# A change to a kernel

A Trainium2 kernel in raw Bass. Each change is traced through the code before it is run; then its result is given, and at the end why.

## The inputs

From the reference program:

~~~python
kernel_name = 'mk_conv_attn_hybrid_d2_conv_nchw128_a54a5c'
~~~

The reference program's inputs, by name, type and shape:

~~~text
x: float32 [8, 128, 64, 64]
L0_conv_pos_proj_w: float32 [128, 128]
L0_conv_local_w: float32 [128, 1, 3, 3]
L0_conv_W_in: float32 [4, 128, 648]
L0_conv_conv_w: float32 [4, 4, 384]
L0_conv_A_log: float32 [4, 8]
L0_conv_dt_bias: float32 [4, 8]
L0_conv_Dp: float32 [4, 8]
L0_conv_norm_w: float32 [4, 256]
L0_conv_W_out: float32 [4, 256, 128]
L0_conv_se_w1: float32 [5, 2]
L0_conv_se_b1: float32 [2]
L0_conv_se_w2: float32 [2, 5]
L0_conv_se_b2: float32 [5]
L0_conv_proj_w: float32 [128, 640]
L0_conv_gn_gamma: float32 [128]
L0_conv_gn_beta: float32 [128]
L1_attn_Wq: float32 [128, 128]
L1_attn_bq: float32 [128]
L1_attn_Wk: float32 [128, 128]
L1_attn_bk: float32 [128]
L1_attn_Wv: float32 [128, 128]
L1_attn_bv: float32 [128]
L1_ffn_router_w: float32 [128, 8]
L1_ffn_router_b: float32 [8]
L1_ffn_expert_w: float32 [8, 128, 128]
L1_ffn_expert_b: float32 [8, 128]
~~~

## The kernel

This version passes the check below. Parts that the changes do not touch are left out, as marked.

~~~python
from contextlib import ExitStack
import numpy as np
import concourse.bass as bass
from concourse import mybir
F32 = mybir.dt.float32
BF16 = mybir.dt.bfloat16
ALU = mybir.AluOpType
ACT = mybir.ActivationFunctionType
AX = mybir.AxisListType
P = 128
NB = 8
HW = 64
L = HW * HW
NBR = 4
DIN, DS, NH, HD = 256, 64, 8, 32
TAPS = 4
XT = 3
Q = 128
UT = 2 * Q
ROWS = UT // HW
NG = L // UT
BG = 2
BU = BG * NBR
ROWF = HW + 6
HEAD = 4
NE = 8
TT = 512
# ... lines 28 to 33 stand in the diff
LOG1P = [0.9999999991556807, -0.499999794913725, 0.33332497543045325, -0.24986496454167328, 0.19885820254416264,
         -0.16087622903223123, 0.12377995638908859, -0.0818804061299571, 0.041006571120306035,
         -0.013187825375511738, 0.0019866963583891365]
def hybrid_kernel(nc, a):
    with ExitStack() as ctx:
        def sb(name, shape, dt=F32):
            return ctx.enter_context(nc.sbuf_tensor(name, shape, dt))
        def sem(name):
            return ctx.enter_context(nc.semaphore(name))
        ident = sb("ident", [P, P])
        upto = sb("upto", [P, P])
        after = sb("after", [P, P])
# ... lines 46 to 49 left out
        sel = sb("sel", [96, 32], BF16)
        ident_b = sb("ident_b", [P, P], BF16)
        never = sb("never", [P, P], BF16)
        nsel = sb("nsel", [96, 32], BF16)
        small = sb("small", [P, 256])
        w_in = sb("w_in", [P, NBR, 648])
        conv_w = sb("conv_w", [P, NBR, XT, TAPS])
# ... lines 57 to 73 left out
        def par(name):
            return small[:, at[name][0]:at[name][1]]
# ... lines 76 to 80 left out
        pre = [sb(f"pre{i}", [P, XT, 3 + UT]) for i in range(2)]
# ... lines 82 to 84 left out
        xbc = [arena[:, i * XT * UT:(i + 1) * XT * UT].rearrange("c (t n) -> c t n", t=XT) for i in range(2, 4)]
        bt = [arena[:, 3072 + i * UT:3072 + (i + 1) * UT] for i in range(2)]
        xtok = [sb(f"xtok{i}", [P, XT, P]) for i in range(2)]
        ebuf = sb("ebuf", [P, NH, P])
        gm = [sb(f"gm{i}", [P, P]) for i in range(2)]
        mix = [sb(f"mix{i}", [P, NH, P]) for i in range(2)]
        xd = [sb(f"xd{i}", [P, 2, DIN]) for i in range(2)]
        dx = [sb(f"dx{i}", [P, DIN]) for i in range(2)]
        state = [sb(f"state{i}", [P, 2, DIN]) for i in range(NBR)]
        hd = [arena[:, 3584 + i * UT:3584 + (i + 1) * UT] for i in range(2)]
# ... lines 95 to 97 left out
        y4 = [sb(f"y4{i}", [P, 2, DIN]) for i in range(2)]
# ... lines 99 to 101 left out
        rs = sb("rs", [P, 2])
        mhalf = sb("mhalf", [P, 2])
        epsy = sb("epsy", [P, 2])
        tz = sb("tz", [P, 2, DIN])
        zg = [sb(f"zg{i}", [P, 2, DIN]) for i in range(2)]
        y5 = sb("y5", [P, 2, DIN])
# ... lines 108 to 112 left out
        ec = [sb(f"ec{i}", [P, 3, GC]) for i in range(2)]
        wd = [sb(f"wd{i}", [P, 2 * NBR, 2, NH]) for i in range(2)]
        cum = [sb(f"cum{i}", [96, UT], BF16) for i in range(2)]
# ... lines 116 to 134 left out
        C = slice(DS, P)
# ... lines 136 to 138 left out
        pz = bank("pz")
        pd = bank("pd", 2)
        py = bank("py")
        pt = bank("pt")
# ... lines 143 to 151 left out
        poly_step, part_step, past_kept, tap_step, y1_ready, y3_ready = (sem(n) for n in
# ... lines 153 to 155 left out
        se_ready, gn_step, group_mm, group_rsqrt, affine_ready, gelu_ready = (sem(n) for n in
            ("se_ready", "gn_step", "group_mm", "group_rsqrt", "affine_ready", "gelu_ready"))
        x1_ready, kv_step, logits_mm, logits_step, gate_step, gates_exp = (sem(n) for n in
            ("x1_ready", "kv_step", "logits_mm", "logits_step", "gate_step", "gates_exp"))
        gates_ready, gates_turned, gates_copied = (sem(n) for n in
# ... lines 161 to 168 stand in the diff
            ("mean_mm", "var_mm", "kv_mm", "q_mm", "expert_mm", "comb_mm"))
        dt_exp, cum_exp, pre_copied, conv_tanh_ready, bt_ready, xtok_ready = (sem(n) for n in
            ("dt_exp", "cum_exp", "pre_copied", "conv_tanh_ready", "bt_ready", "xtok_ready"))
        gm_ready, ebuf_ready, squared, tz_ready, yts_ready, branch_copied = (sem(n) for n in
# ... lines 173 to 184 stand in the diff
            for guard in guards:
                eng.sem_inc(guard, HEAD)
# ... lines 187 to 229 left out
        def _(pool):
# ... lines 231 to 237 left out
            def stage(b, g, i, p):
                pieces = scan_rows(i, ust[p][i][:].rearrange("c (r s) -> c r s", r=ROWS))
                for k, (rows, dst) in enumerate(pieces):
                    ins = pool.tensor_copy(dst, order(i, interior, g)[:, rows, :])
                ins.then_inc(staged, 1)
            with pool.Fori(0, NB) as b:
                pool.wait_ge(xp_ready, b + 1)
                pool.tensor_tensor(sv[:], epsy[:], epsy[:], ALU.mult).then_inc(image_begun, 1)
                for i in range(NBR):
# ... lines 247 to 251 left out
                    ins.then_inc(staged, 1)
                pool.wait_ge(cum_exp, HEAD + b * (NG + 1) + 1)
                pool.tensor_tensor(wd[0][:, :, 1, :], ec[0][:, 1, :].rearrange("c (u h) -> c u h", h=NH),
                                       wd[0][:, :, 0, :], ALU.mult).then_inc(wd_ready, 1)
                def y34(n, m, j, k):
                    pool.wait_ge(y2_ready, HEAD + m + 1)
                    pool.wait_ge(y4_ready, HEAD + m)
                    pool.tensor_tensor(y3[:], y2[:], dx[j][:], ALU.add).then_inc(y3_ready, 1)
                    pool.wait_ge(y3_ready, m + 1)
                    pool.wait_ge(zg_ready, HEAD + n + 1)
                    pool.wait_ge(y5_ready, HEAD + n - 1)
                    pool.tensor_tensor(y4[k % 2][:, j, :], y3[:], zg[k % 2][:, j, :], ALU.mult).then_inc(y4_ready, 1)
                def norm_factor(n):
                    pool.wait_ge(squared, HEAD + 2 * n + 2)
                    pool.wait_ge(y5_ready, HEAD + n)
                    pool.tensor_tensor(sv[:], ss[:], epsy[:], ALU.add).then_inc(sv_ready, 1)
                    pool.wait_ge(sv_ready, n + 1)
# ... lines 269 to 309 stand in the diff
                pool.tensor_tensor(gst[:, 8:9], gst[:, 7:8], mhalf[:, 0:1], ALU.pow).then_inc(group_rsqrt, 1)
# ... lines 311 to 317 stand in the diff
            mm(pyt[:, 0:HW], pos_w[DS:P, :], pos_t[DS:P, :], start=True, stop=True).then_inc(pos_mm, 1)
            pe.wait_ge(selectors_made, 1)
            def project_steps(p):
                for j in range(2):
                    for i in range(NBR):
                        o = XS + (j * NBR + i) * NH
# ... lines 324 to 326 left out
            def sum_decays(p):
                for q, w in enumerate((upto, after, ones)):
                    mm(px[:, XS + GC * (q + 1):XS + GC * (q + 2)], w[:], lna[:], start=True, stop=True,
                       skip_group_check=True)
                for j in range(2):
                    rows = lna3[:, j, :]
                    ins = mm(px[0:96, 2 * UT + j * Q:2 * UT + (j + 1) * Q], rows, upto[:], start=True, stop=True,
                             skip_group_check=True)
                ins.then_inc(cum_mm, 1)
            def project_x(i, p):
                for t in range(XT):
                    ins = mm(px[:, t * UT:(t + 1) * UT], w_in[:, i, DIN + t * P:DIN + (t + 1) * P], ust[p][i][:],
                             start=True, stop=True, skip_group_check=True)
                ins.then_inc(x_mm, 1)
            with pe.Fori(0, NB) as b:
                pe.wait_ge(xp_ready, b + 1)
                pe.wait_ge(staged, HEAD + (b * (NG + 1) + 1) * NBR)
                project_steps(0)
                pe.wait_ge(lna_ready, HEAD + b * (NG + 1) + 1)
                sum_decays(0)
# ... lines 347 to 383 stand in the diff
                        if j == 0:
                            pe.wait_ge(pre_copied, HEAD + x + k + 2)
                        mm(px[C, XS:XS + DIN], xtok[j][:, 2, 0:DS], xd[j][:, 1, :], start=True, stop=True,
# ... lines 387 to 395 stand in the diff
                        mm(py[:, DIN:2 * DIN], xbc[k % 2][C, 2, j * Q:(j + 1) * Q], state[k % NBR][C, j, :],
                               start=True, stop=True, skip_group_check=True).then_inc(y_mm, 1)
# ... lines 398 to 412 left out
                    def project_out(i, n, last):
                        pe.wait_ge(yts_ready, HEAD + n + 1)
                        pe.wait_ge(zg_ready, HEAD + (n + 1 if last else n + 2))
                        for t in range(2):
                            ins = mm(pz[:, 0:UT], w_out[:, i, t, :], yts[:, t, :], start=(t == 0), stop=(t == 1),
                                     skip_group_check=True)
                        ins.then_inc(out_mm, 1)
# ... lines 420 to 459 stand in the diff
                pe.wait_ge(sums_dve, b * 2 + 2)
                mm(pt[:, 0:5], ones[:], sums[:, 0:5], start=True, stop=True).then_inc(desc_mm, 1)
# ... lines 462 to 508 left out
                for s in range(L // P):
                    ins = mm(pz[:, s * NE:(s + 1) * NE], brf[1][:, s * P:(s + 1) * P], router[:], start=True, stop=True,
                             skip_group_check=True)
# ... lines 512 to 520 left out
                with pe.Fori(0, L // (2 * P)) as s2:
# ... lines 522 to 530 left out
                    for h in range(2):
# ... lines 532 to 536 left out
                        for x_ in range(NE):
                            ins = mm(o, mix[h][:, x_, :], ident[:], start=False, stop=(x_ == NE - 1))
                        ins.then_inc(comb_mm, 1)
        @block.scalar
        def _(act):
# ... lines 542 to 548 stand in the diff
            af(never[:], after[:], ACT.Copy, scale=NEVER)
            af(nsel[:], selbase[:], ACT.Copy, scale=-1.0).then_inc(selectors_made, 1)
            af(par("A"), par("A"), ACT.Exp).then_inc(a_step, 1)
            def step_sizes(q):
                act.wait_ge(dtx_ready, HEAD + q + 1)
                act.wait_ge(lna_ready, HEAD + q)
                af(dte[:, 0, :], dtx[:], ACT.Relu)
                af(dte[:, 1, :], dtx[:], ACT.Abs).then_inc(abs_ready, 1)
                act.wait_ge(abs_ready, q + 1)
                af(dte[:, 2, :], dte[:, 1, :], ACT.Exp, scale=-1.0).then_inc(dt_exp, 1)
            def decay_factors(q, p):
# ... lines 560 to 567 stand in the diff
                af(o[:, :, 3:3 + UT], px[:, 0:XS].rearrange("c (t n) -> c t n", t=XT), ACT.Copy).then_inc(pre_copied, 1)
                act.wait_ge(pre_copied, HEAD + xn + 1)
                af(past[i][:], o[:, :, UT:UT + 3], ACT.Copy).then_inc(past_kept, 1)
            def conv_tanh(k, xn):
                act.wait_ge(acc_ready, HEAD + xn + 1)
                act.wait_ge(xbc_ready, HEAD + xn)
                af(th[:], acc[k % 2], ACT.Tanh).then_inc(conv_tanh_ready, 1)
            def copy_b(k, xn):
                act.wait_ge(xbc_ready, HEAD + xn + 1)
                af(bt[k % 2][C, :], xbc[k % 2][0:DS, 2, :], ACT.Copy).then_inc(bt_ready, 1)
            with act.Fori(0, NB) as b:
# ... lines 579 to 605 stand in the diff
                        act.wait_ge(squared, HEAD + m)
                        af(sqj[:], y4[k % 2][:, j, :], ACT.Square, scale=DIN ** -0.5, accum_out=ss[:, j:j + 1]).then_inc(squared, 1)
                    def copy_turned(n):
                        act.wait_ge(yt_mm, HEAD + n + 1)
                        act.wait_ge(out_mm, HEAD + n)
                        af(yts[:].rearrange("c t n -> c (t n)"), pyt[:], ACT.Copy).then_inc(yts_ready, 1)
                    def store_branch(i, n, g):
                        act.wait_ge(out_mm, HEAD + n + 1)
                        pieces = scan_rows(i, pz[:, 0:UT].rearrange("c (r s) -> c r s", r=ROWS))
# ... lines 615 to 649 stand in the diff
                act.wait_ge(local_ready, b + 1)
                af(brf[4], brf[4], ACT.Gelu_apprx_tanh, accum_out=sums[:, 0:1]).then_inc(sums_act, 1)
                for i in range(2):
                    af(brf[i], brf[i], ACT.Copy, accum_out=sums[:, i + 1:i + 2]).then_inc(sums_act, 1)
# ... lines 654 to 707 left out
                with act.Fori(0, L // (2 * P)) as s2:
                    e = act.snap(b * (L // P) + s2 * 2)
                    for h in range(2):
                        act.wait_ge(expert_mm, HEAD + e + h - 1)
                        af(xst[h], brf[1][:, bass.ds(s2 * (2 * P) + h * P, P)], ACT.Copy).then_inc(xst_ready, 1)
        @block.vector
# ... lines 714 to 720 stand in the diff
            dve.wait_ge(weights_in, 16 * len(loads))
            dve.wait_ge(pos_mm, 1)
            v.tensor_scalar(conv_w[:], conv_w[:], 0.5, None, ALU.mult)
# ... lines 724 to 732 left out
            def step_bias(q):
                dve.wait_ge(dt_mm, HEAD + q + 1)
                dve.wait_ge(dt_exp, HEAD + q)
                v.tensor_tensor(dtx[:].rearrange("c (j n) -> c j n", j=2),
                                    px[:, XS:XS + GC].rearrange("c (j n) -> c j n", j=2),
                                    par("dtb").unsqueeze(1).broadcast_to([P, 2, NBR * NH]), ALU.add).then_inc(dtx_ready, 1)
# ... lines 739 to 761 left out
            def split_sums(q, p):
                src = px[0:96, 2 * UT:3 * UT]
                base = q * 5
# ... lines 765 to 767 left out
                v.tensor_tensor(cr[:], src, cum[p][:], ALU.subtract).then_inc(part_step, 1)
                dve.wait_ge(part_step, base + 2)
                v.tensor_copy(cum[p][32:64, :], cr[32:64, :]).then_inc(part_step, 1)
                v.tensor_copy(cum[p][64:96, :], cr[64:96, :]).then_inc(part_step, 1)
                dve.wait_ge(part_step, base + 4)
# ... lines 773 to 794 stand in the diff
                dve.wait_ge(bt_ready, HEAD + xn - 1)
                v.scalar_tensor_tensor(xbc[k % 2].rearrange("c t n -> c (t n)"),
                                           th[:].rearrange("c t n -> c (t n)"), 1.0,
                                           acc[k % 2].rearrange("c t n -> c (t n)"), ALU.add, ALU.mult).then_inc(xbc_ready, 1)
            with dve.Fori(0, NB) as b:
# ... lines 800 to 803 left out
                v.tensor_tensor(interior[:, 0:HW, 0:HW], br[0][:], pos[:, 0, :].unsqueeze(2).broadcast_to([P, HW, HW]),
                                    ALU.add).then_inc(row_added, 1)
                dve.wait_ge(row_added, b + 1)
                v.tensor_tensor(interior[:, 0:HW, 0:HW], interior[:, 0:HW, 0:HW],
                                    pos[:, 1, :].unsqueeze(1).broadcast_to([P, HW, HW]), ALU.add).then_inc(xp_ready, 1)
# ... lines 809 to 822 stand in the diff
                        v.tensor_tensor(
                            xd[j][:].rearrange("c q (h d) -> c q h d", h=NH),
# ... lines 825 to 833 stand in the diff
                    def update_state(i, j, m):
                        dve.wait_ge(state_mm, HEAD + m + 1)
                        dve.wait_ge(hd_ready, HEAD + m + 1)
                        v.tensor_tensor(state[i][C, 1 - j, :], hd[j][C, :], px[C, XS:XS + DIN], ALU.add).then_inc(state_ready, 1)
                    def add_outputs(k, j, m):
                        p, i = k // NBR, k % NBR
                        ji = j * NBR + i
                        dve.wait_ge(y_mm, HEAD + m + 1)
                        dve.wait_ge(y2_ready, HEAD + m)
                        v.tensor_tensor(y1[:].rearrange("c (h d) -> c h d", h=NH),
                                            py[:, DIN:2 * DIN].rearrange("c (h d) -> c h d", h=NH),
                                            ec[p][:, 0, ji * NH:(ji + 1) * NH].unsqueeze(2).broadcast_to([P, NH, HD]),
                                            ALU.mult).then_inc(y1_ready, 1)
                        dve.wait_ge(y1_ready, m + 1)
                        dve.wait_ge(y3_ready, m)
                        v.tensor_tensor(y2[:], y1[:], py[:, 0:DIN], ALU.add).then_inc(y2_ready, 1)
# ... lines 850 to 890 stand in the diff
                    dve.wait_ge(local_step, b * 8 + r)
                    dy, dx_ = r // 3, r % 3
                    ins = v.scalar_tensor_tensor(br[4], xp[:, dy:dy + HW, dx_:dx_ + HW], local_w[:, r:r + 1], br[4],
                                                 ALU.mult, ALU.add)
# ... lines 895 to 1052 left out
def kernel(**inputs):
# ... lines 1054 to 1056 left out
    pre = "L0_conv_"
    w = {k: np.ascontiguousarray(v) for k, v in inputs.items()}
    half = P // 2
# ... lines 1060 to 1098 left out
~~~

## The check

Each version is built for the chip and then run in the instruction-level simulator with its race detector on. The run must end, and the outputs must be finite and agree with the reference within bounds. A version can fail by a data race, a semaphore race, a deadlock, NaN or inf, wrong values, a read of memory that it has not written, or a refusal by the build. The simulator fills memory that was never written with NaN and refuses most reads of bytes that still belong to an earlier tile.

## Change 1, to the kernel above

~~~diff
--- before.py
+++ after.py
@@ -28,6 +28,8 @@
 NT = L // TT
 NEVER = -1e30
 LN_EPS, GN_EPS = 1e-5, 1e-5
+CONVS = NG * NBR + 1
+AHEAD = 2 * NG * NBR + 1
 GC = 2 * NBR * NH
 SE_STEPS, GN_STEPS, GATE_STEPS = 7, 5, 19
 TROW = TT // HW
@@ -161,8 +163,8 @@
             ("gates_ready", "gates_turned", "gates_copied"))
         staged, wd_ready, dx_ready, hd_ready, y4_ready, rs_ready = (sem(n) for n in
             ("staged", "wd_ready", "dx_ready", "hd_ready", "y4_ready", "rs_ready"))
-        dt_mm, cum_mm, x_mm, turn_mm, pairs_mm, decay_mm = (sem(n) for n in
-            ("dt_mm", "cum_mm", "x_mm", "turn_mm", "pairs_mm", "decay_mm"))
+        dt_mm, cum_mm, x_mm, pairs_mm, decay_mm = (sem(n) for n in
+            ("dt_mm", "cum_mm", "x_mm", "pairs_mm", "decay_mm"))
         y_mm, state_mm, z_mm, yt_mm, out_mm, proj_mm = (sem(n) for n in
             ("y_mm", "state_mm", "z_mm", "yt_mm", "out_mm", "proj_mm"))
         mean_mm, var_mm, kv_mm, q_mm, expert_mm, comb_mm = (sem(n) for n in
@@ -173,12 +175,12 @@
             ("gm_ready", "ebuf_ready", "squared", "tz_ready", "yts_ready", "branch_copied"))
         proj_copied, squares_ready, rstd_ready, k_ready, q_ready, xst_ready = (sem(n) for n in
             ("proj_copied", "squares_ready", "rstd_ready", "k_ready", "q_ready", "xst_ready"))
-        ln_ready, = (sem(n) for n in
-            ("ln_ready",))
+        ln_ready, y5_ready = (sem(n) for n in
+            ("ln_ready", "y5_ready"))
         dtx_ready, lna_ready, cum_ready, acc_ready, xbc_ready, mix_ready = (sem(n) for n in
             ("dtx_ready", "lna_ready", "cum_ready", "acc_ready", "xbc_ready", "mix_ready"))
-        xd_ready, state_ready, y2_ready, zg_ready, y5_ready, fused_ready = (sem(n) for n in
-            ("xd_ready", "state_ready", "y2_ready", "zg_ready", "y5_ready", "fused_ready"))
+        xd_ready, state_ready, y2_ready, zg_ready, fused_ready = (sem(n) for n in
+            ("xd_ready", "state_ready", "y2_ready", "zg_ready", "fused_ready"))
         centered, normed, kv_summed, x2_ready, weighed, out_ready = (sem(n) for n in
             ("centered", "normed", "kv_summed", "x2_ready", "weighed", "out_ready"))
         def head_start(eng, guards):
@@ -269,41 +271,48 @@
                     pool.tensor_tensor(rs[:], sv[:], mhalf[:], ALU.pow).then_inc(rs_ready, 1)
                 with pool.Fori(0, NG // BG) as gg:
                     u, c = pool.snap(b * (NG * NBR) + gg * BU), pool.snap(b * (NG * NBR * 2) + gg * 2 * BU)
+                    a_ = pool.snap(b * AHEAD + gg * 2 * BU)
                     g17, g2 = pool.snap(b * (NG + 1) + gg * BG), pool.snap(gg * BG)
+                    def skip_term(j, m, t):
+                        pool.wait_ge(xtok_ready, HEAD + t + 1)
+                        pool.wait_ge(y4_ready, HEAD + m - 1)
+                        pool.tensor_tensor(
+                            dx[j][:].rearrange("c (h d) -> c h d", h=NH),
+                            xtok[j][:, 0:2, :].rearrange("c a (h d) -> c (a h) d", d=HD),
+                            par("Dp")[:, i * NH:(i + 1) * NH].unsqueeze(2).broadcast_to([P, NH, HD]),
+                            ALU.mult).then_inc(dx_ready, 1)
+                    def decay_state(j, m):
+                        pool.wait_ge(cum_exp, HEAD + g17 + p + 1)
+                        pool.wait_ge(state_ready, HEAD + (m - 1 if j == 0 else m))
+                        dec = ec[p][:, 2, (j * NBR + i) * NH:(j * NBR + i + 1) * NH]
+                        pool.tensor_tensor(
+                            hd[j].rearrange("c (h d) -> c h d", h=NH),
+                            state[i][:, j, :].rearrange("c (h d) -> c h d", h=NH),
+                            dec.unsqueeze(2).broadcast_to([P, NH, HD]), ALU.mult).then_inc(hd_ready, 1)
                     for k in range(BU):
                         i, p = k % NBR, k // NBR
                         n, m = u + k, c + 2 * k
-                        for j in range(2):
-                            pool.wait_ge(xtok_ready, HEAD + m + j + 1)
-                            pool.wait_ge(y4_ready, HEAD + m + j - 1)
+                        if i == 3:
+                            pool.wait_ge(cum_exp, HEAD + g17 + p + 2)
+                            pool.wait_ge(xd_ready, HEAD + m - 6)
+                            w = 1 - p
                             pool.tensor_tensor(
-                                dx[j][:].rearrange("c (h d) -> c h d", h=NH),
-                                xtok[j][:, 0:2, :].rearrange("c a (h d) -> c (a h) d", d=HD),
-                                par("Dp")[:, i * NH:(i + 1) * NH].unsqueeze(2).broadcast_to([P, NH, HD]), ALU.mult).then_inc(dx_ready, 1)
-                            if j == 0 and k > 0:
-                                y34(n - 1, m - 1, 1, k - 1)
-                                norm_factor(n - 1)
-                            pool.wait_ge(cum_exp, HEAD + g17 + p + 1)
-                            pool.wait_ge(state_ready, HEAD + (m - 1 if j == 0 else m + 1))
-                            if j == 0 and i < 2:
-                                pool.wait_ge(z_mm, HEAD + b * (NG * NBR) + (g2 + p + 1) * NBR + 2 * i + 1 - 7)
-                            dec = ec[p][:, 2, (j * NBR + i) * NH:(j * NBR + i + 1) * NH]
-                            pool.tensor_tensor(
-                                hd[j].rearrange("c (h d) -> c h d", h=NH),
-                                state[i][:, j, :].rearrange("c (h d) -> c h d", h=NH),
-                                dec.unsqueeze(2).broadcast_to([P, NH, HD]), ALU.mult).then_inc(hd_ready, 1)
-                            if j == 0 and i < 2:
-                                for q in (2 * i, 2 * i + 1):
-                                    stage(b, g2 + p + 1, q, 1 - p)
-                            if j == 0 and i == 3:
-                                pool.wait_ge(cum_exp, HEAD + g17 + p + 2)
-                                pool.wait_ge(xd_ready, HEAD + m - 2)
-                                w = 1 - p
-                                pool.tensor_tensor(
-                                    wd[w][:, :, 1, :], ec[w][:, 1, :].rearrange("c (u h) -> c u h", h=NH),
-                                    wd[w][:, :, 0, :], ALU.mult).then_inc(wd_ready, 1)
-                            if j == 1:
-                                y34(n, m, 0, k)
+                                wd[w][:, :, 1, :], ec[w][:, 1, :].rearrange("c (u h) -> c u h", h=NH),
+                                wd[w][:, :, 0, :], ALU.mult).then_inc(wd_ready, 1)
+                        decay_state(0, m)
+                        if k > 0:
+                            y34(n - 1, m - 1, 1, k - 1)
+                        skip_term(0, m, a_ + 2 * k)
+                        if k > 0:
+                            norm_factor(n - 1)
+                        if i == 0:
+                            pool.wait_ge(z_mm, HEAD + n)
+                        skip_term(1, m + 1, a_ + 2 * k + 1)
+                        if i == 0:
+                            for q in range(NBR):
+                                stage(b, g2 + p + 1, q, 1 - p)
+                        decay_state(1, m + 1)
+                        y34(n, m, 0, k)
                     y34(u + BU - 1, c + 2 * BU - 1, 1, BU - 1)
                     norm_factor(u + BU - 1)
                 pool.wait_ge(gn_step, b * GN_STEPS + 4)
@@ -311,7 +320,7 @@
         @block.tensor
         def _(pe):
             mm = nc.tensor.matmul
-            head_start(pe, (dt_mm, cum_mm, x_mm, turn_mm, pairs_mm, decay_mm, y_mm, state_mm, z_mm, yt_mm, out_mm,
+            head_start(pe, (dt_mm, cum_mm, x_mm, pairs_mm, decay_mm, y_mm, state_mm, z_mm, yt_mm, out_mm,
                             proj_mm, mean_mm, var_mm, kv_mm, q_mm, expert_mm, comb_mm))
             pe.wait_ge(weights_in, 16 * len(loads))
             mm(pt[:, 0:HW], pos_w[0:DS, :], pos_t[0:DS, :], start=True, stop=True)
@@ -347,37 +356,40 @@
                 pe.wait_ge(cum_exp, HEAD + b * (NG + 1) + 1)
                 pe.wait_ge(cum_ready, HEAD + b * (NG + 1) + 1)
                 project_x(0, 0)
+                def decays(k, j, g, q):
+                    p, i = k // NBR % 2, k % NBR
+                    pe.wait_ge(cum_ready, HEAD + g + k // NBR + 1)
+                    pe.wait_ge(ebuf_ready, HEAD + q)
+                    part = cum[p][:, j * Q:(j + 1) * Q]
+                    for half in range(2):
+                        r = i * NH + half * 4
+                        mm(pd[:, half * 512:(half + 1) * 512], ident_b[:], never[:].unsqueeze(1).broadcast_to([P, 4, P]),
+                           start=True, stop=False, skip_group_check=True)
+                        mm(pd[:, half * 512:(half + 1) * 512], part, nsel[:, r:r + 4].unsqueeze(2).broadcast_to([96, 4, P]),
+                           start=False, stop=False, skip_group_check=True)
+                        for h in range(4):
+                            ins = mm(pd[:, half * 512 + h * Q:half * 512 + (h + 1) * Q],
+                                     sel[:, r + h:r + h + 1].broadcast_to([96, P]), part,
+                                     start=False, stop=(h == 3), skip_group_check=True)
+                    ins.then_inc(decay_mm, 1)
+                def turn_and_pair(k, j, v_, q):
+                    pe.wait_ge(xbc_ready, HEAD + v_ + k + 1)
+                    pe.wait_ge(xtok_ready, HEAD + q)
+                    pe.wait_ge(gm_ready, HEAD + q)
+                    for t in range(XT):
+                        nc.tensor.transpose(pt[:, t * P:(t + 1) * P], xbc[k % 2][:, t, j * Q:(j + 1) * Q], ident[:])
+                    pe.wait_ge(bt_ready, HEAD + v_ + k + 1)
+                    mm(pt[:, XT * P:XT * P + P], bt[k % 2][C, j * Q:(j + 1) * Q],
+                       xbc[k % 2][C, 2, j * Q:(j + 1) * Q], start=True, stop=True,
+                       skip_group_check=True).then_inc(pairs_mm, 1)
+                decays(0, 0, b * (NG + 1), b * AHEAD)
+                pe.wait_ge(pre_copied, HEAD + b * CONVS + 1)
+                project_x(1, 0)
+                turn_and_pair(0, 0, b * CONVS, b * AHEAD)
                 with pe.Fori(0, NG // BG) as gg:
                     u, c = pe.snap(b * (NG * NBR) + gg * BU), pe.snap(b * (NG * NBR * 2) + gg * 2 * BU)
-                    x, g17 = pe.snap(b * (NG * NBR + 1) + gg * BU), pe.snap(b * (NG + 1) + gg * BG)
-                    us = pe.snap(b * ((NG + 1) * NBR) + gg * BU)
-                    def turn(k, j, m):
-                        pe.wait_ge(xbc_ready, HEAD + x + k + 1)
-                        pe.wait_ge(gm_ready, HEAD + m)
-                        pe.wait_ge(xtok_ready, HEAD + m)
-                        for t in range(XT):
-                            ins = nc.tensor.transpose(pt[:, t * P:(t + 1) * P], xbc[k % 2][:, t, j * Q:(j + 1) * Q], ident[:])
-                        ins.then_inc(turn_mm, 1)
-                    def decays(k, j, m):
-                        p, i = k // NBR, k % NBR
-                        pe.wait_ge(cum_ready, HEAD + g17 + p + 1)
-                        pe.wait_ge(ebuf_ready, HEAD + m)
-                        part = cum[p][:, j * Q:(j + 1) * Q]
-                        for half in range(2):
-                            r = i * NH + half * 4
-                            mm(pd[:, half * 512:(half + 1) * 512], ident_b[:], never[:].unsqueeze(1).broadcast_to([P, 4, P]),
-                               start=True, stop=False, skip_group_check=True)
-                            mm(pd[:, half * 512:(half + 1) * 512], part, nsel[:, r:r + 4].unsqueeze(2).broadcast_to([96, 4, P]),
-                               start=False, stop=False, skip_group_check=True)
-                            for h in range(4):
-                                ins = mm(pd[:, half * 512 + h * Q:half * 512 + (h + 1) * Q], sel[:, r + h:r + h + 1].broadcast_to([96, P]), part,
-                                         start=False, stop=(h == 3), skip_group_check=True)
-                        ins.then_inc(decay_mm, 1)
-                    def pairs(k, j, m):
-                        pe.wait_ge(bt_ready, HEAD + x + k + 1)
-                        pe.wait_ge(xtok_ready, HEAD + m + 1)
-                        mm(pt[:, XT * P:XT * P + P], bt[k % 2][C, j * Q:(j + 1) * Q],
-                               xbc[k % 2][C, 2, j * Q:(j + 1) * Q], start=True, stop=True, skip_group_check=True).then_inc(pairs_mm, 1)
+                    x, g17 = pe.snap(b * CONVS + gg * BU), pe.snap(b * (NG + 1) + gg * BG)
+                    us, a_ = pe.snap(b * ((NG + 1) * NBR) + gg * BU), pe.snap(b * AHEAD + gg * 2 * BU)
                     def add_state(k, j, m):
                         pe.wait_ge(xd_ready, HEAD + m + 1)
                         pe.wait_ge(state_ready, HEAD + m)
@@ -387,9 +399,9 @@
                                skip_group_check=True).then_inc(state_mm, 1)
                     def outputs(k, j, m):
                         pe.wait_ge(mix_ready, HEAD + m + 1)
+                        pe.wait_ge(xd_ready, HEAD + m + 1)
                         pe.wait_ge(y2_ready, HEAD + m)
-                        if j == 1:
-                            pe.wait_ge(state_ready, HEAD + m)
+                        pe.wait_ge(state_ready, HEAD + m)
                         for h in range(NH):
                             mm(py[:, h * HD:(h + 1) * HD], mix[j][:, h, :], xd[j][:, 0, h * HD:(h + 1) * HD],
                                start=True, stop=True, skip_group_check=True)
@@ -420,40 +432,38 @@
                     for k in range(BU):
                         n, m = u + k, c + 2 * k
                         p, i = k // NBR, k % NBR
-                        if i == 2:
+                        decays(k, 1, g17, a_ + 2 * k + 1)
+                        turn_and_pair(k, 1, x, a_ + 2 * k + 1)
+                        if i == 1:
                             pe.wait_ge(staged, HEAD + us + NBR * (p + 2))
-                            pe.wait_ge(pre_copied, HEAD + x + k + 1)
+                            pe.wait_ge(pre_copied, HEAD + x + k + 2)
                             pe.wait_ge(state_ready, HEAD + m)
                             project_steps(1 - p)
-                        if i == 3:
+                        if i == 2:
                             pe.wait_ge(lna_ready, HEAD + g17 + p + 2)
-                            pe.wait_ge(pre_copied, HEAD + x + k + 1)
+                            pe.wait_ge(pre_copied, HEAD + x + k + 2)
                             pe.wait_ge(state_ready, HEAD + m)
                             sum_decays(1 - p)
-                        turn(k, 0, m)
-                        decays(k, 0, m)
-                        pairs(k, 0, m)
-                        pe.wait_ge(staged, HEAD + us + k + 2)
-                        pe.wait_ge(pre_copied, HEAD + x + k + 1)
-                        pe.wait_ge(state_ready, HEAD + m)
+                        outputs(k, 0, m)
+                        if i == 1:
+                            pe.wait_ge(dtx_ready, HEAD + g17 + p + 2)
                         if i == 2:
-                            pe.wait_ge(dtx_ready, HEAD + g17 + p + 2)
-                        if i == 3:
                             pe.wait_ge(cum_exp, HEAD + g17 + p + 2)
                             pe.wait_ge(cum_ready, HEAD + g17 + p + 2)
-                        project_x((k + 1) % NBR, ((k + 1) // NBR) % 2)
-                        turn(k, 1, m + 1)
                         add_state(k, 0, m)
-                        decays(k, 1, m + 1)
-                        pairs(k, 1, m + 1)
-                        outputs(k, 0, m)
                         gate(k, n)
                         if k > 0:
                             turn_back(n - 1)
+                        decays(k + 1, 0, g17, a_ + 2 * k + 2)
                         add_state(k, 1, m + 1)
                         outputs(k, 1, m + 1)
                         if k > 0:
                             project_out((k - 1) % NBR, n - 1, False)
+                        turn_and_pair(k + 1, 0, x, a_ + 2 * k + 2)
+                        pe.wait_ge(staged, HEAD + us + k + 3)
+                        pe.wait_ge(pre_copied, HEAD + x + k + 2)
+                        pe.wait_ge(state_ready, HEAD + m + 2)
+                        project_x((k + 2) % NBR, ((k + 2) // NBR) % 2)
                     turn_back(u + BU - 1)
                     project_out(NBR - 1, u + BU - 1, True)
                 pe.wait_ge(sums_act, b * 3 + 3)
@@ -542,7 +552,7 @@
             af = nc.scalar.activation
             head_start(act, (dt_exp, cum_exp, pre_copied, conv_tanh_ready, bt_ready, xtok_ready, gm_ready, ebuf_ready,
                              squared, tz_ready, yts_ready, branch_copied, proj_copied, squares_ready, rstd_ready, k_ready,
-                             q_ready, xst_ready, ln_ready))
+                             q_ready, xst_ready, ln_ready, y5_ready))
             act.wait_ge(weights_in, 16 * len(loads))
             af(sel[:], selbase[:], ACT.Copy)
             af(ident_b[:], ident[:], ACT.Copy)
@@ -560,8 +570,8 @@
                 act.wait_ge(cum_mm, HEAD + q + 1)
                 act.wait_ge(cum_ready, HEAD + q + 1)
                 af(ec[p][:].rearrange("c a n -> c (a n)"), px[:, XS + GC:XS + 4 * GC], ACT.Exp).then_inc(cum_exp, 1)
-            def copy_pre(k, i, xn):
-                act.wait_ge(x_mm, HEAD + xn + 1)
+            def copy_pre(k, i, b, xn):
+                act.wait_ge(x_mm, HEAD + xn + b + 1)
                 act.wait_ge(acc_ready, HEAD + xn - 1)
                 o = pre[k % 2]
                 af(o[:, :, 0:3], past[i][:], ACT.Copy)
@@ -579,27 +589,28 @@
                 step_sizes(b * (NG + 1))
                 act.wait_ge(hd_ready, HEAD + b * (NG * NBR * 2))
                 decay_factors(b * (NG + 1), 0)
-                copy_pre(0, 0, b * (NG * NBR + 1))
-                conv_tanh(0, b * (NG * NBR + 1))
-                copy_b(0, b * (NG * NBR + 1))
+                copy_pre(0, 0, b, b * CONVS)
+                conv_tanh(0, b * CONVS)
+                copy_b(0, b * CONVS)
+                def copy_tokens(j, m, q):
+                    act.wait_ge(pairs_mm, HEAD + q + 1)
+                    act.wait_ge(xd_ready, HEAD + m - 1)
+                    act.wait_ge(dx_ready, HEAD + m - 1)
+                    act.wait_ge(state_mm, HEAD + m - 1)
+                    af(xtok[j][:], pt[:, 0:XT * P].rearrange("c (t n) -> c t n", t=XT), ACT.Copy).then_inc(xtok_ready, 1)
+                    act.wait_ge(mix_ready, HEAD + m - 1)
+                    af(gm[j][:], pt[:, XT * P:(XT + 1) * P], ACT.Copy).then_inc(gm_ready, 1)
+                def decay_exp(m, q):
+                    act.wait_ge(decay_mm, HEAD + q + 1)
+                    act.wait_ge(mix_ready, HEAD + m)
+                    af(ebuf[:].rearrange("c h t -> c (h t)"), pd[:], ACT.Exp).then_inc(ebuf_ready, 1)
+                decay_exp(b * (NG * NBR * 2), b * AHEAD)
+                copy_tokens(0, b * (NG * NBR * 2), b * AHEAD)
                 with act.Fori(0, NG // BG) as gg:
                     u, c = act.snap(b * (NG * NBR) + gg * BU), act.snap(b * (NG * NBR * 2) + gg * 2 * BU)
-                    x, g17 = act.snap(b * (NG * NBR + 1) + gg * BU), act.snap(b * (NG + 1) + gg * BG)
+                    x, a_ = act.snap(b * CONVS + gg * BU), act.snap(b * AHEAD + gg * 2 * BU)
+                    g17 = act.snap(b * (NG + 1) + gg * BG)
                     g2 = act.snap(gg * BG)
-                    def copy_tokens(j, m):
-                        act.wait_ge(turn_mm, HEAD + m + 1)
-                        act.wait_ge(xd_ready, HEAD + m - 1)
-                        act.wait_ge(dx_ready, HEAD + m - 1)
-                        act.wait_ge(state_mm, HEAD + m - 1)
-                        af(xtok[j][:], pt[:, 0:XT * P].rearrange("c (t n) -> c t n", t=XT), ACT.Copy).then_inc(xtok_ready, 1)
-                    def decay_exp(j, m):
-                        act.wait_ge(decay_mm, HEAD + m + 1)
-                        act.wait_ge(mix_ready, HEAD + m)
-                        af(ebuf[:].rearrange("c h t -> c (h t)"), pd[:], ACT.Exp).then_inc(ebuf_ready, 1)
-                    def copy_pairs(j, m):
-                        act.wait_ge(pairs_mm, HEAD + m + 1)
-                        act.wait_ge(mix_ready, HEAD + m - 1)
-                        af(gm[j][:], pt[:, XT * P:(XT + 1) * P], ACT.Copy).then_inc(gm_ready, 1)
                     def square(k, j, m):
                         act.wait_ge(y4_ready, HEAD + m + 1)
                         act.wait_ge(rs_ready, HEAD + u + k)
@@ -615,35 +626,42 @@
                         for rows, src in pieces:
                             ins = af(order(i, br[i][:], g)[:, rows, :], src, ACT.Copy)
                         ins.then_inc(branch_copied, 1)
+                    def norm_outputs(k, n):
+                        act.wait_ge(rs_ready, HEAD + n + 1)
+                        act.wait_ge(yt_mm, HEAD + n)
+                        for j in range(2):
+                            ins = af(y5[:, j, :], y4[k % 2][:, j, :], ACT.Copy, scale=rs[:, j:j + 1])
+                        ins.then_inc(y5_ready, 1)
                     for k in range(BU):
                         n, m = u + k, c + 2 * k
                         p, i = k // NBR, k % NBR
+                        copy_pre(k + 1, (k + 1) % NBR, b, x + k + 1)
+                        copy_tokens(1, m + 1, a_ + 2 * k + 1)
                         if i == 2:
-                            step_sizes(g17 + p + 1)
-                        copy_tokens(0, m)
-                        if i == 3:
                             act.wait_ge(y2_ready, HEAD + m - 4)
                             act.wait_ge(hd_ready, HEAD + m - 4)
                             decay_factors(g17 + p + 1, 1 - p)
-                        copy_pairs(0, m)
-                        decay_exp(0, m)
+                        decay_exp(m + 1, a_ + 2 * k + 1)
                         if k > 0:
                             square(k - 1, 1, m - 1)
-                        copy_pre(k + 1, (k + 1) % NBR, x + k + 1)
-                        copy_tokens(1, m + 1)
-                        copy_pairs(1, m + 1)
-                        decay_exp(1, m + 1)
+                        if i == 1:
+                            step_sizes(g17 + p + 1)
+                        if k > 0:
+                            norm_outputs(k - 1, n - 1)
                         act.wait_ge(z_mm, HEAD + n + 1)
                         act.wait_ge(zg_ready, HEAD + n)
                         af(tz[:].rearrange("c j d -> c (j d)"), pz[:], ACT.Tanh, scale=0.5).then_inc(tz_ready, 1)
-                        conv_tanh(k + 1, x + k + 1)
                         if k > 0:
                             copy_turned(n - 1)
+                        conv_tanh(k + 1, x + k + 1)
+                        decay_exp(m + 2, a_ + 2 * k + 2)
                         square(k, 0, m)
                         copy_b(k + 1, x + k + 1)
                         if k > 0:
                             store_branch((k - 1) % NBR, n - 1, g2 + (k - 1) // NBR)
+                        copy_tokens(0, m + 2, a_ + 2 * k + 2)
                     square(BU - 1, 1, c + 2 * BU - 1)
+                    norm_outputs(BU - 1, u + BU - 1)
                     copy_turned(u + BU - 1)
                     store_branch(NBR - 1, u + BU - 1, g2 + BG - 1)
                 act.wait_ge(branch_copied, HEAD + (b + 1) * (NG * NBR))
@@ -714,7 +732,7 @@
         def _(dve):
             v = nc.vector
             head_start(dve, (image_done, dtx_ready, lna_ready, cum_ready, acc_ready, xbc_ready, mix_ready, xd_ready, state_ready,
-                             y2_ready, zg_ready, y5_ready, fused_ready, centered, normed, kv_summed, x2_ready, weighed,
+                             y2_ready, zg_ready, fused_ready, centered, normed, kv_summed, x2_ready, weighed,
                              out_ready))
             v.memset(xp[:], 0.0)
             v.memset(eps[:], LN_EPS)
@@ -773,22 +791,23 @@
                 v.tensor_tensor(cr2[64:96, :], cr[64:96, :], cum[p][64:96, :], ALU.subtract).then_inc(part_step, 1)
                 dve.wait_ge(part_step, base + 5)
                 v.tensor_copy(cum[p][64:96, :], cr2[64:96, :]).then_inc(cum_ready, 1)
-            def convolve(k, i, xn):
-                dve.wait_ge(pre_copied, HEAD + xn + 1)
-                dve.wait_ge(xbc_ready, HEAD + xn - 1)
+            def convolve(k, i, xn, taps):
                 base = xn * (XT * (TAPS - 1))
                 o = acc[k % 2]
-                for t in range(XT):
-                    v.tensor_scalar(o[:, t, :], pre[k % 2][:, t, 0:UT], conv_w[:, i, t, 0:1], None, ALU.mult).then_inc(tap_step, 1)
-                for r in range(1, TAPS):
+                for r in taps:
                     for t in range(XT):
-                        dve.wait_ge(tap_step, base + (r - 1) * XT + t + 1)
-                        last = r == TAPS - 1
-                        ins = v.scalar_tensor_tensor(o[:, t, :], pre[k % 2][:, t, r:r + UT], conv_w[:, i, t, r:r + 1],
-                                                     o[:, t, :], ALU.mult, ALU.add)
-                        if not last:
+                        if r == 0:
+                            dve.wait_ge(pre_copied, HEAD + xn + 1)
+                            dve.wait_ge(xbc_ready, HEAD + xn - 1)
+                            ins = v.tensor_scalar(o[:, t, :], pre[k % 2][:, t, 0:UT], conv_w[:, i, t, 0:1], None, ALU.mult)
+                        else:
+                            dve.wait_ge(tap_step, base + (r - 1) * XT + t + 1)
+                            ins = v.scalar_tensor_tensor(o[:, t, :], pre[k % 2][:, t, r:r + UT], conv_w[:, i, t, r:r + 1],
+                                                         o[:, t, :], ALU.mult, ALU.add)
+                        if r < TAPS - 1:
                             ins.then_inc(tap_step, 1)
-                ins.then_inc(acc_ready, 1)
+                if TAPS - 1 in taps:
+                    ins.then_inc(acc_ready, 1)
             def silu(k, xn, m):
                 dve.wait_ge(conv_tanh_ready, HEAD + xn + 1)
                 dve.wait_ge(y_mm, HEAD + m)
@@ -809,14 +828,15 @@
                 step_bias(b * (NG + 1))
                 softplus(b * (NG + 1), 0)
                 split_sums(b * (NG + 1), 0)
-                convolve(0, 0, b * (NG * NBR + 1))
-                silu(0, b * (NG * NBR + 1), b * (NG * NBR * 2))
+                convolve(0, 0, b * CONVS, range(TAPS))
+                silu(0, b * CONVS, b * (NG * NBR * 2))
                 with dve.Fori(0, NG // BG) as gg:
                     u, c = dve.snap(b * (NG * NBR) + gg * BU), dve.snap(b * (NG * NBR * 2) + gg * 2 * BU)
-                    x, g17 = dve.snap(b * (NG * NBR + 1) + gg * BU), dve.snap(b * (NG + 1) + gg * BG)
-                    def scale_tokens(k, j, m):
+                    x, a_ = dve.snap(b * CONVS + gg * BU), dve.snap(b * AHEAD + gg * 2 * BU)
+                    g17 = dve.snap(b * (NG + 1) + gg * BG)
+                    def scale_tokens(k, j, m, q):
                         p, i = k // NBR, k % NBR
-                        dve.wait_ge(xtok_ready, HEAD + m + 1)
+                        dve.wait_ge(xtok_ready, HEAD + q + 1)
                         dve.wait_ge(wd_ready, HEAD + g17 + p + 1)
                         dve.wait_ge(y_mm, HEAD + m - 1)
                         ji = j * NBR + i
@@ -825,9 +845,9 @@
                             xtok[j][:, 0:2, :].rearrange("c a (h d) -> c (a h) d", d=HD)
                             .unsqueeze(1).broadcast_to([P, 2, NH, HD]),
                             wd[p][:, ji, :, :].unsqueeze(3).broadcast_to([P, 2, NH, HD]), ALU.mult).then_inc(xd_ready, 1)
-                    def mix_pairs(j, m):
-                        dve.wait_ge(ebuf_ready, HEAD + m + 1)
-                        dve.wait_ge(gm_ready, HEAD + m + 1)
+                    def mix_pairs(j, m, q):
+                        dve.wait_ge(ebuf_ready, HEAD + q + 1)
+                        dve.wait_ge(gm_ready, HEAD + q + 1)
                         dve.wait_ge(y_mm, HEAD + m - 1)
                         v.tensor_tensor(mix[j][:], ebuf[:], gm[j][:].unsqueeze(1)
                                             .broadcast_to([P, NH, P]), ALU.mult).then_inc(mix_ready, 1)
@@ -850,41 +870,30 @@
                     for k in range(BU):
                         n, m = u + k, c + 2 * k
                         p, i = k // NBR, k % NBR
+                        mix_pairs(0, m, a_ + 2 * k)
+                        scale_tokens(k, 0, m, a_ + 2 * k)
+                        if i == 1:
+                            step_bias(g17 + p + 1)
                         if i == 2:
-                            step_bias(g17 + p + 1)
-                        scale_tokens(k, 0, m)
-                        if i == 3:
                             split_sums(g17 + p + 1, 1 - p)
-                        mix_pairs(0, m)
-                        convolve(k + 1, (k + 1) % NBR, x + k + 1)
-                        if k > 0:
-                            k1 = k - 1
-                            dve.wait_ge(rs_ready, HEAD + n)
-                            dve.wait_ge(yt_mm, HEAD + n - 1)
-                            for j in range(2):
-                                ins = v.tensor_scalar(y5[:, j, :], y4[k1 % 2][:, j, :], rs[:, j:j + 1], None, ALU.mult)
-                            ins.then_inc(y5_ready, 1)
-                        update_state(i, 0, m)
-                        scale_tokens(k, 1, m + 1)
-                        mix_pairs(1, m + 1)
-                        add_outputs(k, 0, m)
+                        convolve(k + 1, (k + 1) % NBR, x + k + 1, (0, 1))
+                        scale_tokens(k, 1, m + 1, a_ + 2 * k + 1)
+                        mix_pairs(1, m + 1, a_ + 2 * k + 1)
+                        convolve(k + 1, (k + 1) % NBR, x + k + 1, (2, 3))
                         dve.wait_ge(tz_ready, HEAD + n + 1)
                         dve.wait_ge(y4_ready, HEAD + m - 2)
                         v.scalar_tensor_tensor(zg[k % 2][:].rearrange("c j d -> c (j d)"),
-                                                   tz[:].rearrange("c j d -> c (j d)"), 1.0, pz[:], ALU.add, ALU.mult).then_inc(zg_ready, 1)
+                                               tz[:].rearrange("c j d -> c (j d)"), 1.0, pz[:],
+                                               ALU.add, ALU.mult).then_inc(zg_ready, 1)
+                        add_outputs(k, 0, m)
+                        update_state(i, 0, m)
                         silu(k + 1, x + k + 1, m)
                         update_state(i, 1, m + 1)
                         add_outputs(k, 1, m + 1)
-                        if i == 2:
+                        if i == 1:
                             softplus(g17 + p + 1, 1 - p)
-                    k1 = BU - 1
-                    dve.wait_ge(rs_ready, HEAD + u + BU)
-                    dve.wait_ge(yt_mm, HEAD + u + BU - 1)
-                    for j in range(2):
-                        ins = v.tensor_scalar(y5[:, j, :], y4[k1 % 2][:, j, :], rs[:, j:j + 1], None, ALU.mult)
-                    ins.then_inc(y5_ready, 1)
                 dve.wait_ge(branch_copied, HEAD + (b + 1) * (NG * NBR))
-                dve.wait_ge(bt_ready, HEAD + (b + 1) * (NG * NBR + 1))
+                dve.wait_ge(bt_ready, HEAD + (b + 1) * CONVS)
                 dve.wait_ge(xp_ready, b + 1)
                 v.tensor_scalar(br[4], xp[:, 0:HW, 0:HW], local_w[:, 0:1], None, ALU.mult).then_inc(local_step, 1)
                 for r in range(1, 9):
~~~

### Trace

1. Hunks, in order.
 - Constants: CONVS = 65, AHEAD = 129 (NG = 16, NBR = 4, BU = 8).
 - Semaphores: `turn_mm` is removed; `y5_ready` moves to the ACT group.
 - Pool: the loop becomes `skip_term` (dx) and `decay_state` (hd), with a new order and all four `stage` calls at i == 0.
 - PE: prologue `decays`, `project_x(1,0)` and `turn_and_pair(0,0)`; the body runs one half-step ahead. Touches px, pt, pd, py.
 - ACT: prologue `decay_exp` and `copy_tokens`; `norm_outputs` writes y5; `copy_pre` takes b.
 - DVE: `convolve` is split by taps, y5 leaves, work is reordered.

2. Does any wait on `turn_mm` survive? `copy_tokens` now waits `pairs_mm`. The pairs matmul follows the three transposes on PE, and MATMULs complete in order, so one increment covers all of pt. No printed line still uses the name.

3. Do the x_mm counts agree? Each image has `project_x(0,0)`, `project_x(1,0)` and 64 in the loop, so 66. `copy_pre` waits `HEAD + xn + b + 1` with xn = 65b + idx, giving 66b + idx + 1. The 66th product has no reader. Its own waits in the last trip (gg = 7, k = 7, b = 0) are staged 56+10 = 66 of 68, pre_copied 56+9 = 65 and state_ready 128, all reachable.

4. Do the AHEAD counts agree? One `decays`, pair, `decay_exp` and `copy_tokens` run before the loop and two per k, so 129. The last is q = 112+14+2 = 128, and the next image starts at 129. `decays(8,0)` uses p = 8//4%2 = 0 and waits `cum_ready, HEAD + g17 + 3` = 17 at gg = 7, which `split_sums(g17+2, 0)` supplies at k = 6. The counts close.

5. Is px bank 1 shared safely? `add_state` waits `pre_copied, HEAD + x + k + 2`, so ACT has finished with product k+1. At i == 1 it follows the `dtx_ready` wait, at i == 2 the waits on `cum_exp` and `cum_ready`. `project_x(k+2)` waits state_ready m+2, after both DVE reads of the state columns. The bank is safe.

6. `add_state(k,0)` now follows `outputs(k,0)`. Does `scale_tokens(k+1,0,m+2)`, waiting only y_mm m+1, overwrite xd[0] under it? It also waits for that token copy, and `copy_tokens(0, m+2, ...)` waits `state_mm, HEAD + m - 1` with its m equal to m+2, that is m+1: `add_state(k,0)` is done. The second wait covers it.

7. xbc and bt: `silu(k+1)` waits y_mm m, so `outputs(k-1,1)` and the earlier `turn_and_pair(k-1,1)` are done. `copy_b` follows xbc_ready, which protects bt. ust: `stage` at i == 0 follows `z_mm, HEAD + n`; the earlier unit's last gate and its earlier projections have completed.

8. ec: at i == 2, `y2_ready` and `hd_ready` at m-4 equal the start of the unit, so all readers of the older factors are done. `wd` at i == 3 waits xd_ready m-6, again the unit start. Both fit.

9. Tap counts: r = 0, 1, 2 give nine increments per convolution; taps (2,3) wait base+4 onward for r = 2. Only r = 3 sends acc_ready. This matches the base of `xn * 9`.

10. y5 on ACT: `norm_outputs` waits rs_ready n+1 and yt_mm n, so rs exists and the older y5 has been turned. `scale=rs[:, j:j+1]` is a [P,1] pointer scale, legal on ScalarE. Pool's waits on y5_ready before rewriting y4 and rs still count one per n. The body of `turn_back` and the waits in `gate` are left out.

11. Is there a cycle? At a middle k = 2: PE `turn_and_pair(2,1)`; `sum_decays` needs lna_ready from DVE's end of k = 1; DVE `split_sums` and ACT `decay_factors` follow; `decay_exp(m+1)` needs mix m+1; square and `norm_outputs(1)` need Pool's `y34(1)` and `norm_factor`, which need y2 from k = 1; tanh needs the gate; `copy_turned` needs y5, already done; conv_tanh needs acc, which DVE makes before waiting tz. Pool `decay_state(1)` needs `update_state(0)`, which needs only hd0. No printed wait points back.

12. Pool's own chains. Pool waits on itself after a write in `y34` (`pool.wait_ge(y3_ready, m + 1)`) and in `norm_factor` (`sv_ready`, a wait of Pool on Pool). `y34` reads `dx[j][:]` with no wait on dx_ready. So what orders the dx write before this read?
 - dx[1] of k: `y34(n, m, 0, k)` is issued after it, and the later `y34(..., 1, k)` waits y4_ready for that one. Covered.
 - dx[0] for k > 0: `norm_factor(n-1)` is issued after `skip_term(0)`, and its sv_ready wait stands before `y34(n,m,0,k)`. Covered.
 - dx[0] for k = 0: there is no `norm_factor` and no `y34` between.

13. Before the change, k = 0 issued dx0, hd0, staging, dx1, hd1, y34. The hd1 wait on state_ready m+1 came through `update_state`, which waits hd_ready m+1; hd0 was issued after dx0, so its completion carried dx0. Now `decay_state(0, m)` is issued before `skip_term(0, m, ...)`, so hd_ready m+1 says nothing of dx0.

14. Does another wait carry it? With gg = 0, k = 0, b = 0, m = 0, the instructions between wait as follows, apart from `cum_exp`, which `decay_state(0, m)` had already waited for:
 - z_mm HEAD+0 is an older event.
 - xtok_ready HEAD+2 comes from `copy_tokens(1, 1, 1)`, which waits dx_ready HEAD+0, one short of dx0.
 - y4_ready HEAD+0 is an older event.
 - state_ready HEAD+1 comes from `add_state(0,0)` and hd0.
 - y2_ready HEAD+1 comes through zg, tz and gate, and ACT's k = 0 path has no square or norm.
 
 No printed wait among them depends on dx_ready HEAD+1. The first wait on that value is `copy_tokens(0, m+2)`, after `square(0,0,m)`, which itself needs this y4. The bodies of gate and of line 387 are left out, but neither involves dx by the printed names. The pattern repeats at k = 0 of every trip.

15. Does queue order close it? dx[0] is written and read on the same partitions, hence by the same Q7 core; the Trainium skill's GPSIMD page warns of stale reads across different cores. A semaphore-based detector sees only a Pool write and a later Pool read of dx[0] with no completion wait between. The kernel's own y3_ready and sv_ready waits, on the same partitions, suggest the detector wants such a wait. On silicon the values would probably be right.

16. Weighing: counts, banks and waits otherwise close, with no cycle or unwritten read found. The one uncovered edge is Pool dx[0], from `skip_term(0, m, ...)` to `y34(n, m, 0, k)` at k = 0, opened by moving `decay_state(0, m)` ahead. The likely first failure is a data race there in the first image; the remaining doubt is whether the detector orders Pool against itself.

Verdict before the run: it fails with a data race (chance of passing: 40 in 100).

### Result

The version failed with a data race.

~~~text
RaceCondition: Single-core race (core 0)
READ(dx0) without proper synchronization with prior op WRITE(dx0) which is Pool instruction #19, but this READ is only synchronized with Pool instructions through #18.
Prior Instruction I-236 :  PL TensorTensor wait:S[y4_ready]>=R[Pool_tmp_224] out=[dt.float32@dx0_set:[[256, 128], [1, 256]]] in=[dt.float32@xtok0_set:[[384, 128], [1, 256]], dt.float32@small_set+64:[[256, 128], [1, 8], [0, 32]]] op=AluOpType.mult  update:S[dx_ready]++1
Current Instruction I-296 :  PL TensorTensor wait:S[y4_ready]>=R[Pool_tmp_249] out=[dt.float32@y3_set:[[256, 128], [1, 256]]] in=[dt.float32@y2_set:[[256, 128], [1, 256]], dt.float32@dx0_set:[[256, 128], [1, 256]]] op=AluOpType.add  update:S[y3_ready]++1
~~~

## Trying a fix

Steps 12 to 14 found this fault. Instruction #19, the WRITE of dx0, is I-236 in `skip_term(0, m, ...)`; the READ is I-296, the add into y3 in `y34`. That read is synchronized with Pool only through #18, so a wait on `dx_ready` is missing.

~~~diff
--- before.py
+++ after.py
@@ -257,4 +257,5 @@
                                        wd[0][:, :, 0, :], ALU.mult).then_inc(wd_ready, 1)
                 def y34(n, m, j, k):
+                    pool.wait_ge(dx_ready, HEAD + m + 1)
                     pool.wait_ge(y2_ready, HEAD + m + 1)
                     pool.wait_ge(y4_ready, HEAD + m)
~~~

Each `skip_term` adds one to `dx_ready`, two per k, so HEAD + m + 1 names the write that `y34` reads, for both halves. Every such write is issued earlier on Pool, so the wait cannot close a cycle. The later dx1 increment follows dx0 in the same queue. The remaining risk is a second fault that this race hid, in the moved work or in the left-out bodies of `gate` and `turn_back`. Chance of passing: 77 in 100.

The patched version passed the check.

The run confirms that the one added wait ends the race; the patched version was not run on a chip. The patch cures the fault and keeps the whole new order. For k > 0, and for `dx[1]`, other waits already gave this order, so there it adds none. The printed lines show no second place to mend. The hunks of the change passed together, so none is proven alone.

## Why change 1 failed

The rule of the check comes from the message: a Pool read must be ordered by a wait or an explicit drain behind the earlier Pool write of the same bytes, directly or through a chain of waits, and queue order alone does not count.

The earlier kernel had the same `y34` lines, but issued dx0 before hd0. Its wait on `state_ready` before hd1 led through `update_state` to `hd_ready`, and so covered dx0 as well.

On a chip the checker probably objects alone: both operands span the same 128 partitions, so each Q7 core reads what it wrote itself, and the skill's GPSIMD page names stale reads only across different cores. Not run.

The trace in hindsight. The verdict was right, and for the real cause. Steps 12 to 14 decided it: they found `y34` reading `dx[j][:]` without a `dx_ready` wait, isolated k = 0, and saw that the moved `decay_state(0, m)` had taken away the cover.

Three details need correcting. Step 11 says `update_state(0)` needs only hd0; it also waits `state_mm, HEAD + m + 1`. Step 14 calls line 387 left out, but the diff prints it as the tail of `add_state`. Step 14 also says that ACT's k = 0 path has no square, which holds only up to the tanh: `square(0, 0, m)` follows.

Step 10 and part of step 14 leaned on left-out lines (`turn_back`, `gate`). Step 15 left open whether the detector orders Pool against itself; the message settles that queue order does not. Its remark about silicon stays not run. The pass of the patched version settles, for the simulator, the doubts about counts and deadlock.

To carry over. When instructions on one Pool queue are reordered, list for each read of a Pool-written buffer the wait that reaches that write. An indirect chain through a neighbour's semaphore covers only what was issued up to that neighbour, and the first pass of an unrolled loop, here k = 0 in every trip of `gg`, may lack the waits of later passes.
